# A change to a kernel

A Trainium2 kernel in Tile for eight cores. Each change is traced through the code before it is run; then its result is given, and at the end why.

## The inputs

From the reference program:

~~~python
kernel_name = 'mk_decoder_postln_d1_seqx_r8_24f122'
~~~

The reference program's inputs, by name, type and shape, before any split over the cores:

~~~text
x: bfloat16 [16, 128, 256]
ctx_512: bfloat16 [16, 128, 64]
L0_attn_Wqkv_w: bfloat16 [288, 256]
L0_attn_Wqkv_b: bfloat16 [288]
L0_attn_out_w: bfloat16 [256, 256]
L0_attn_out_b: bfloat16 [256]
L0_ffn_gate_w: bfloat16 [256, 8]
L0_ffn_base_gate_up: bfloat16 [256, 1024]
L0_ffn_base_down: bfloat16 [512, 256]
L0_ffn_expert_gate_up: bfloat16 [8, 256, 1024]
L0_ffn_expert_down: bfloat16 [8, 512, 256]
~~~

## The kernel

This version passes the check below.

~~~python
import concourse.bass as bass
import concourse.tile as tile
from concourse import mybir
from concourse.masks import make_identity
from concourse.kernels.custom_comms.mesh import tile_mesh_allgather_device
F32 = mybir.dt.float32
I32 = mybir.dt.int32
BF = mybir.dt.bfloat16
ALU = mybir.AluOpType
ACTF = mybir.ActivationFunctionType
AX = mybir.AxisListType
LIM = 1.0e25
def input_shard_spec():
    sh = ("core_a", "core_b", "hbm")
    return {"x": (sh, None, None), "ctx_512": (sh, None, None)}
def kernel(tc, ins, outs):
    nc = tc.nc
    x, ctx = ins["x"], ins["ctx_512"]
    Wqkv, bqkv = ins["L0_attn_Wqkv_w"], ins["L0_attn_Wqkv_b"]
    Wo, bo = ins["L0_attn_out_w"], ins["L0_attn_out_b"]
    gw = ins["L0_ffn_gate_w"]
    bgu, bdn = ins["L0_ffn_base_gate_up"], ins["L0_ffn_base_down"]
    egu, edn = ins["L0_ffn_expert_gate_up"], ins["L0_ffn_expert_down"]
    out = outs[0]
    NB = 2
    with (
        tc.sbuf_pool(name="const", bufs=1) as cp,
        tc.sbuf_pool(name="wt", bufs=1) as wp,
        tc.sbuf_pool(name="work", bufs=2) as sp,
        tc.sbuf_pool(name="pp", bufs=8) as ppool,
        tc.sbuf_pool(name="hp", bufs=3) as hp,
        tc.sbuf_pool(name="sgp", bufs=5) as sgp,
        tc.psum_pool(name="psm", bufs=2) as psm,
        tc.psum_pool(name="psya", bufs=1) as psya,
        tc.psum_pool(name="psyb", bufs=1) as psyb,
        tc.psum_pool(name="psx", bufs=2) as px,
    ):
        ybanks = [psya, psyb]
        wps = {}
        def bank(name):
            return px.tile([128, 4, 128], F32, name=name)
        def misc(shape, dt):
            return psm.tile(shape, dt, name="m")
        def ybank(b, shape):
            return ybanks[b].tile(shape, F32, name="y" + "ab"[b])
        wz = cp.tile([128, 224], BF, name="wz")
        nc.vector.memset(wz[:], 0.0)
        def warm(n, where="yb"):
            if where not in wps:
                wps[where] = psm.tile([128, 224], F32, name="m") if where == "m" else ybanks["ya yb".split().index(where)].tile([128, 224], F32, name=where)
            for _ in range(n):
                nc.tensor.matmul(wps[where][:], lhsT=wz[:, 0:128], rhs=wz[:], start=True, stop=True, skip_group_check=True)
            if where != "yb":
                del wps[where]
        xb = cp.tile([128, NB, 256], BF, name="xb")
        nc.scalar.dma_start(out=xb[:, 0, :], in_=x[0])
        wq_s = cp.tile([128, 2, 256], BF, name="wq_s")
        nc.sync.dma_start(out=wq_s[:], in_=Wqkv[0:256, :].rearrange("(c p) d -> p c d", p=128))
        wkv_s = cp.tile([32, 256], BF, name="wkv_s")
        nc.sync.dma_start(out=wkv_s[:], in_=Wqkv[256:288, :])
        nc.sync.dma_start(out=xb[:, 1, :], in_=x[1])
        ident = cp.tile([128, 128], BF, name="ident")
        make_identity(nc, ident[:])
        brow = cp.tile([128, 288], BF, name="brow")
        borow = cp.tile([128, 256], BF, name="borow")
        nc.vector.memset(brow[:], 0.0)
        nc.vector.memset(borow[:], 0.0)
        nc.scalar.dma_start(out=brow[0:1, :], in_=bqkv.rearrange("(o e) -> o e", o=1))
        cb_s = cp.tile([128, NB, 64], BF, name="cb_s")
        nc.sync.dma_start(out=cb_s[:], in_=ctx.rearrange("b p d -> p b d"))
        wo_s = cp.tile([128, 2, 256], BF, name="wo_s")
        nc.sync.dma_start(out=wo_s[:], in_=Wo.rearrange("(c p) d -> p c d", p=128))
        gw_s = cp.tile([128, 2, 8], BF, name="gw_s")
        nc.sync.dma_start(out=gw_s[:], in_=gw.rearrange("(c p) e -> p c e", p=128))
        nc.sync.dma_start(out=borow[0:1, :], in_=bo.rearrange("(o e) -> o e", o=1))
        gus, dns = [], []
        for e in range(9):
            g = wp.tile([128, 2, 1024], BF, name=f"gu{e}")
            d = wp.tile([128, 4, 256], BF, name=f"dn{e}")
            gs = bgu if e == 0 else egu[e - 1]
            ds = bdn if e == 0 else edn[e - 1]
            nc.sync.dma_start(out=g[:], in_=gs.rearrange("(c p) n -> p c n", p=128))
            nc.sync.dma_start(out=d[:], in_=ds.rearrange("(c p) n -> p c n", p=128))
            gus.append(g)
            dns.append(d)
        WkP = cp.tile([128, 2, 2, 128], BF, name="WkP")
        nc.vector.memset(WkP[:], 0.0)
        bkP = cp.tile([128, 2, 128], BF, name="bkP")
        nc.vector.memset(bkP[:], 0.0)
        onesr = cp.tile([128, 128], BF, name="onesr")
        nc.vector.memset(onesr[:], 0.0)
        nc.vector.memset(onesr[0:1, :], 1.0)
        cpads = []
        for b in range(NB):
            cpad = cp.tile([128, 2, 4, 128], BF, name=f"cpad{b}")
            nc.vector.memset(cpad[:], 0.0)
            cpads.append(cpad)
        vA = cp.tile([128, NB, 17], BF, name="vA")
        nc.vector.memset(vA[:], 1.0)
        vX = []
        for b in range(NB):
            v_ = cp.tile([128, 8, 9], BF, name=f"vX{b}")
            nc.vector.memset(v_[:], 1.0)
            vX.append(v_)
        mhalf = cp.tile([128, 1], F32, name="mhalf")
        nc.gpsimd.memset(mhalf[:], -0.5)
        epsc = cp.tile([128, 1], F32, name="epsc")
        nc.gpsimd.memset(epsc[:], 1e-5)
        NEG = -1.0e30
        mk = cp.tile([128, 2, 128], BF, name="mk")
        nc.gpsimd.memset(mk[:, 1, :], 0.0)
        nc.gpsimd.affine_select(out=mk[:, 1, :], in_=mk[:, 1, :], pattern=[[1, 128]],
                                compare_op=ALU.is_ge, fill=NEG, base=0, channel_multiplier=-1)
        mk01 = cp.tile([128, 128], BF, name="mk01")
        nc.gpsimd.memset(mk01[:], 1.0)
        nc.gpsimd.affine_select(out=mk01[:], in_=mk01[:], pattern=[[1, 128]],
                                compare_op=ALU.is_ge, fill=0.0, base=0, channel_multiplier=-1)
        for gi in range(2):
            nc.gpsimd.tensor_copy(
                out=bkP[:, gi, :].rearrange("p (j r) -> p j r", j=4)[:, :, gi * 16:gi * 16 + 16],
                in_=brow[:, 256:272].unsqueeze(1).to_broadcast([128, 4, 16]))
        for b in range(NB):
            for gi in range(4):
                nc.gpsimd.tensor_copy(
                    out=cpads[b][:, :, gi, :].rearrange("p c (j r) -> p c j r", j=4)[:, :, :, gi * 8:gi * 8 + 8],
                    in_=cb_s[:, b, :].rearrange("p (c j d) -> p c j d", c=2, j=4))
        for b in range(NB):
            nc.gpsimd.tensor_copy(out=vX[b][:, :, 0:8], in_=cb_s[:, b, :].rearrange("p (g d) -> p g d", g=8))
        pre = cp.tile([128, 1], F32, name="pre")
        onesf = cp.tile([128, 1], F32, name="onesf")
        nc.gpsimd.memset(onesf[:], 1.0)
        xT = cp.tile([128, 2, 256], BF, name="xT")
        WT = cp.tile([128, 2, 288], BF, name="WT")
        bT = cp.tile([128, 4], F32, name="bT")
        def prep_x(b):
            ps = misc([128, 2, 128], BF)
            for dc in range(2):
                nc.tensor.transpose(ps[:, dc, :], xb[:, b, dc * 128:(dc + 1) * 128], ident[:])
            nc.vector.tensor_copy(out=xT[:, :, b * 128:(b + 1) * 128], in_=ps[:])
        def prep_w():
            pw = []
            for dc in range(2):
                ps = px.tile([128, 288], BF, name="xf"[dc])
                for c in range(2):
                    nc.tensor.transpose(ps[:, c * 128:(c + 1) * 128], wq_s[:, c, dc * 128:(dc + 1) * 128], ident[:])
                pw.append(ps)
            yield
            for dc in range(2):
                ps = pw[dc]
                nc.tensor.transpose(ps[:, 256:288], wkv_s[:, dc * 128:(dc + 1) * 128], ident[0:32, 0:32])
                if dc == 0:
                    nc.scalar.copy(out=WT[:, 0, :], in_=ps[:])
                else:
                    nc.vector.tensor_copy(out=WT[:, 1, :], in_=ps[:])
            yield
            for gi in range(2):
                nc.vector.tensor_copy(
                    out=WkP[:, :, gi, :].rearrange("p c (j r) -> p c j r", j=4)[:, :, :, gi * 16:gi * 16 + 16],
                    in_=WT[:, :, 256:272].unsqueeze(2).to_broadcast([128, 2, 4, 16]))
        def prep_bias():
            ps = misc([128, 4], F32)
            for c in range(2):
                nc.tensor.matmul(ps[:, c:c + 1], lhsT=brow[:, c * 128:(c + 1) * 128], rhs=onesr[:, 0:1], start=True, stop=True)
            for gi in range(2):
                nc.tensor.matmul(ps[:, 2 + gi:3 + gi], lhsT=bkP[:, gi, :], rhs=onesr[:, 0:1], start=True, stop=True)
            nc.vector.tensor_copy(out=bT[:], in_=ps[:])
        qTs, kPs = [None] * NB, [None] * NB
        def project_q(b):
            tb = slice(b * 128, (b + 1) * 128)
            qT = qTs[b] = cp.tile([128, 2, 128], BF, name=f"qT{b}")
            ps = misc([128, 2, 128], F32)
            for c in range(2):
                for dc in range(2):
                    nc.tensor.matmul(ps[:, c, :], lhsT=WT[:, dc, c * 128:(c + 1) * 128], rhs=xT[:, dc, tb], start=(dc == 0), stop=(dc == 1))
            yield
            nc.vector.tensor_tensor(out=qT[:], in0=ps[:], in1=bT[:, 0:2].unsqueeze(2).to_broadcast([128, 2, 128]), op=ALU.add)
        def project_k(b):
            tb = slice(b * 128, (b + 1) * 128)
            kP = kPs[b] = cp.tile([128, 2, 128], BF, name=f"kP{b}")
            if b == 0:
                ps = [px.tile([128, 128], F32, name=n)[:] for n in "xf"]
            else:
                both = misc([128, 2, 128], F32)
                ps = [both[:, gi, :] for gi in range(2)]
            for gi in range(2):
                for dc in range(2):
                    nc.tensor.matmul(ps[gi], lhsT=WkP[:, dc, gi, :], rhs=xT[:, dc, tb], start=(dc == 0), stop=(dc == 1))
            yield
            nc.scalar.activation(out=kP[:, 0, :], in_=ps[0], func=ACTF.Identity, bias=bT[:, 2:3])
            if b == 0:
                nc.vector.tensor_scalar(out=kP[:, 1, :], in0=ps[1], scalar1=bT[:, 3:4], scalar2=None, op0=ALU.add)
            else:
                nc.scalar.activation(out=kP[:, 1, :], in_=ps[1], func=ACTF.Identity, bias=bT[:, 3:4])
        def values():
            ps = misc([128, NB, 16], F32)
            for b in range(NB):
                for dc in range(2):
                    nc.tensor.matmul(ps[:, b, :], lhsT=xT[:, dc, b * 128:(b + 1) * 128], rhs=WT[:, dc, 272:288], start=(dc == 0), stop=False)
                nc.tensor.matmul(ps[:, b, :], lhsT=onesr[:], rhs=brow[:, 272:288], start=False, stop=True)
            nc.vector.tensor_copy(out=vA[:, :, 0:16], in_=ps[:])
        mpads = [cp.tile([128, 128], BF, name=f"mpad{i}") for i in range(4)]
        sel1 = cp.tile([128, 4], F32, name="sel1")
        sel = cp.tile([128, 4, 128], BF, name="sel")
        def prep_max():
            nc.gpsimd.memset(mk[:, 0, :], 0.0)
            nc.gpsimd.affine_select(out=mk[:, 0, :], in_=mk[:, 0, :], pattern=[[-1, 128]],
                                    compare_op=ALU.is_ge, fill=NEG, base=0, channel_multiplier=1)
            for mp_ in mpads:
                nc.vector.memset(mp_[:], 0.0)
            nc.vector.tensor_reduce(out=sel1[:], in_=ident[:].rearrange("p (j r) -> p r j", j=4)[:, 0:4, :],
                                    axis=AX.X, op=ALU.add)
            nc.gpsimd.tensor_copy(out=sel[:], in_=sel1[:].unsqueeze(2).to_broadcast([128, 4, 128]))
        nblk = [0]
        def attn_block_max(qf, kf, scale, masked):
            mpad = mpads[nblk[0] % 4]
            nblk[0] += 1
            Ss = []
            for hf in range(2):
                tl = [bank("xf"[hf])[:] for _ in range(2)]
                if masked:
                    for jj in range(2):
                        nc.tensor.matmul(tl[jj], lhsT=ident[:],
                                         rhs=mk[:, 0, :].unsqueeze(1).to_broadcast([128, 4, 128]),
                                         start=True, stop=False, skip_group_check=True)
                for u in range(4):
                    for jj in range(2):
                        j = hf * 2 + jj
                        nc.tensor.matmul(tl[jj][:, u, :], lhsT=qf(j, u), rhs=kf(j, u), start=not masked, stop=True,
                                         skip_group_check=True)
                for jj in range(2):
                    j = hf * 2 + jj
                    nc.vector.tensor_reduce(out=mpad[:, 32 * j:32 * j + 4], in_=tl[jj], axis=AX.X, op=ALU.max, negate=True)
            P = []
            for hf in range(2):
                mps = misc([128, 128], BF)
                hs = slice(64 * hf, 64 * hf + 64)
                nc.tensor.transpose(mps[hs, :], mpad[:, hs], ident[:])
                mT = sp.tile([128, 128], BF, name=f"mT{hf}")
                nc.vector.tensor_copy(out=mT[hs, :], in_=mps[hs, :])
                tl = [bank("xf"[hf])[:] for _ in range(2)]
                if masked:
                    for jj in range(2):
                        nc.tensor.matmul(tl[jj], lhsT=ident[:],
                                         rhs=mk[:, 1, :].unsqueeze(1).to_broadcast([128, 4, 128]),
                                         start=True, stop=False, skip_group_check=True)
                for u in range(4):
                    for jj in range(2):
                        j = hf * 2 + jj
                        nc.tensor.matmul(tl[jj][:, u, :], lhsT=kf(j, u), rhs=qf(j, u), start=(not masked and u == 0), stop=False,
                                         skip_group_check=True)
                for u in range(4):
                    for jj in range(2):
                        j = hf * 2 + jj
                        nc.tensor.matmul(tl[jj][:, u, :], lhsT=sel[32 * j:32 * j + 32, u, :],
                                         rhs=mT[32 * j:32 * j + 32, :], start=False, stop=True,
                                         skip_group_check=True)
                for jj in range(2):
                    pt = ppool.tile([128, 4, 128], BF, name="P")
                    nc.scalar.activation(out=pt[:], in_=tl[jj], func=ACTF.Exp, scale=scale)
                    P.append(pt)
            return P
        def scores_half(hf, items, scale, mask=None):
            tl = [bank("xf"[hf])[:] for _ in range(2)]
            if mask == "pe":
                for jj in range(2):
                    nc.tensor.matmul(tl[jj], lhsT=ident[:], rhs=mk[:, 1, :].unsqueeze(1).to_broadcast([128, 4, 128]),
                                     start=True, stop=False, skip_group_check=True)
            for its in zip(items(2 * hf), items(2 * hf + 1)):
                for jj in range(2):
                    l, r, u0, n = its[jj]
                    nc.tensor.matmul(tl[jj][:, u0:u0 + n, :], lhsT=l, rhs=r, start=(mask != "pe"), stop=True, skip_group_check=True)
            P = []
            for jj in range(2):
                pt = ppool.tile([128, 4, 128], BF, name="P")
                nc.scalar.activation(out=pt[:], in_=tl[jj], func=ACTF.Exp, scale=scale)
                P.append(pt)
            return P
        def ln_agg(st, pool=True, center=None):
            mv = sp.tile([128, 2], F32, name="mv")
            nc.vector.bn_aggr(out=mv[:], in_=st)
            yield "ag"
            rs = sp.tile([128, 1], F32, name="rs")
            if pool:
                ve = sp.tile([128, 1], F32, name="ve")
                nc.vector.tensor_scalar_add(out=ve[:], in0=mv[:, 1:2], scalar1=1e-5)
                nc.gpsimd.tensor_tensor(out=rs[:], in0=ve[:], in1=mhalf[:], op=ALU.pow)
                yield "ve"
                if center is not None:
                    nc.vector.tensor_scalar(out=center[0], in0=center[1], scalar1=mv[:, 0:1], scalar2=None, op0=ALU.subtract)
            else:
                sd = sp.tile([128, 1], F32, name="sd")
                nc.scalar.activation(out=sd[:], in_=mv[:, 1:2], func=ACTF.Sqrt, bias=epsc[:])
                nc.vector.tensor_scalar(out=center[0], in0=center[1], scalar1=mv[:, 0:1], scalar2=None, op0=ALU.subtract)
                nc.vector.reciprocal(out=rs[:], in_=sd[:])
            return mv, rs
        def ln_stats(xp, pool=True, center=None):
            st = sp.tile([128, 6], F32, name="st")
            nc.vector.bn_stats(out=st[:], in_=xp)
            yield "bn"
            return (yield from ln_agg(st[:], pool, center))
        def result(g):
            while True:
                try:
                    next(g)
                except StopIteration as e:
                    return e.value
        RC = cp.tile([128, NB, 48], F32, name="RC")
        cnt = cp.tile([1, 1], I32, name="cnt")
        def check_all():
            hi = sp.tile([128, 96], F32, name="hi")
            ok = sp.tile([128, 96], F32, name="ok")
            okc = sp.tile([128, 1], F32, name="okc")
            rc = RC[:].rearrange("p b h -> p (b h)")
            nc.vector.tensor_scalar(out=hi[:], in0=rc, scalar1=LIM, scalar2=None, op0=ALU.is_le)
            nc.vector.scalar_tensor_tensor(out=ok[:], in0=rc, scalar=1.0 / LIM, in1=hi[:], op0=ALU.is_ge, op1=ALU.mult, accum_out=okc[:])
            yield
            ps = misc([1, 1], F32)
            nc.tensor.matmul(ps[:], lhsT=onesf[:, 0:1], rhs=okc[:], start=True, stop=True)
            nc.vector.tensor_copy(out=cnt[:], in_=ps[:])
        WoT = cp.tile([128, 2, 256], BF, name="WoT")
        x2Ts = [cp.tile([128, 2, 128], BF, name=f"x2T{b}") for b in range(NB)]
        xss = [cp.tile([128, 8, 2, 128], BF, name=f"xs{b}") for b in range(NB)]
        x2h = [cp.tile([128, 256], BF, name=f"x2h{b}") for b in range(NB)]
        x2l = [cp.tile([128, 256], BF, name=f"x2l{b}") for b in range(NB)]
        kX = [cp.tile([128, 2, 4, 128], BF, name=f"kX{b}") for b in range(NB)]
        def self_attn(b, safe):
            qT, kP = qTs[b], kPs[b]
            P = []
            if safe:
                def scores(hf, mask=None):
                    return scores_half(hf, lambda j: [
                        (kP[32 * j:32 * j + 32, gi, :], qT[32 * j:32 * j + 32, :, :], 2 * gi, 2) for gi in range(2)], 0.25, mask)
                def cut_off(pt):
                    nc.vector.tensor_tensor(out=pt[:], in0=pt[:], in1=mk01[:].unsqueeze(1).to_broadcast([128, 4, 128]), op=ALU.mult)
                P += scores(0, "pe" if b == 1 else None)
                yield "s1"
                P += scores(1)
                yield "s2"
                for j in range(2 * b, 4):
                    cut_off(P[j])
                    yield f"m{j}"
            else:
                P = attn_block_max(
                    lambda j, u: qT[32 * j:32 * j + 32, u % 2, :],
                    lambda j, u: kP[32 * j:32 * j + 32, u // 2, :], 0.25, True)
            pv = ybank(b, [128, 16, 17])
            for j in range(4):
                for u in range(4):
                    h = 8 * (u % 2) + 2 * j + u // 2
                    nc.tensor.matmul(pv[:, h, :], lhsT=P[j][:, u, :], rhs=vA[:, b, :], start=True, stop=True)
            yield "pv"
            rec = RC[:, b, 0:16]
            nc.vector.reciprocal(out=rec, in_=pv[:, :, 16])
            cx = sp.tile([128, 16, 16], BF, name="cx")
            nc.vector.tensor_tensor(out=cx[:], in0=pv[:, :, 0:16], in1=rec.unsqueeze(2).to_broadcast([128, 16, 16]), op=ALU.mult)
            yield "cx"
            ps = misc([128, 2, 128], BF)
            cxf = cx[:].rearrange("p h d -> p (h d)")
            for dc in range(2):
                nc.tensor.transpose(ps[:, dc, :], cxf[:, dc * 128:(dc + 1) * 128], ident[:])
            yield "t"
            cT = sp.tile([128, 2, 128], BF, name="cT")
            nc.vector.tensor_copy(out=cT[:], in_=ps[:])
            yield "ct"
            ao = ybank(b, [128, 256])
            nc.tensor.matmul(ao[:], lhsT=onesr[:], rhs=borow[:], start=True, stop=False)
            nc.tensor.matmul(ao[:], lhsT=ident[:], rhs=xb[:, b, :], start=False, stop=False)
            yield "rb"
            for dc in range(2):
                nc.tensor.matmul(ao[:], lhsT=cT[:, dc, :], rhs=WoT[:, dc, :], start=False, stop=(dc == 1))
            yield "ao"
            xm = sp.tile([128, 256], F32, name="xm")
            mv, rs = yield from ln_stats(ao[:], center=(xm[:], ao[:]))
            yield "st"
            x1b = sp.tile([128, 256], BF, name="x1b")
            nc.vector.tensor_scalar(out=x1b[:], in0=xm[:], scalar1=rs[:], scalar2=None, op0=ALU.mult)
            x1 = sp.tile([128, 256], F32, name="x1")
            nc.gpsimd.tensor_scalar(out=x1[:], in0=xm[:], scalar1=rs[:], scalar2=None, op0=ALU.mult)
            yield "x1"
            ps = misc([128, 2, 128], BF)
            for dc in range(2):
                nc.tensor.transpose(ps[:, dc, :], x1b[:, dc * 128:(dc + 1) * 128], ident[:])
            yield "xt"
            x1T = sp.tile([128, 2, 128], BF, name="x1T")
            nc.vector.tensor_copy(out=x1T[:], in_=ps[:])
            x1s[b] = (x1T, x1)
            yield "xc"
        def cross_attn(b, safe):
            x1T, x1 = x1s[b]
            pv = ybank(b, [128, 32, 9])
            xo = sp.tile([128, 256], F32, name="xo")
            xp = sp.tile([128, 256], F32, name="xp")
            st = sp.tile([128, 2, 6], F32, name="st2")
            def apply_v(c, P, js):
                for j in js:
                    for u in range(4):
                        g = 4 * c + j
                        nc.tensor.matmul(pv[:, 4 * g + u, :], lhsT=P[j][:, u, :], rhs=vX[b][:, g, :], start=True, stop=True)
            def finish(c):
                hs, cs = slice(16 * c, 16 * c + 16), slice(128 * c, 128 * c + 128)
                rec = RC[:, b, 16 + 16 * c:32 + 16 * c]
                nc.vector.reciprocal(out=rec, in_=pv[:, hs, 8])
                yield f"r{c}"
                nc.vector.tensor_tensor(out=xo[:, cs].rearrange("p (h d) -> p h d", h=16), in0=pv[:, hs, 0:8],
                                        in1=rec.unsqueeze(2).to_broadcast([128, 16, 8]), op=ALU.mult)
                yield f"o{c}"
                nc.vector.tensor_tensor(out=xp[:, cs], in0=xo[:, cs], in1=x1[:, cs], op=ALU.add)
                nc.vector.bn_stats(out=st[:, c, :], in_=xp[:, cs])
                yield f"f{c}"
            if safe:
                def scores(c, hf):
                    return scores_half(hf, lambda j: [
                        (kX[b][32 * j:32 * j + 32, c, u, :], x1T[32 * j:32 * j + 32, c, :], u, 1) for u in range(4)], 8.0 ** -0.5)
                P0 = scores(0, 0)
                yield "p1"
                P0 += scores(0, 1)
                yield "p2"
                apply_v(0, P0, (0, 1))
                yield "v1"
                P1 = scores(1, 0)
                yield "p3"
                P1 += scores(1, 1)
                yield "p4"
                apply_v(0, P0, (2, 3))
                yield "v2"
                if b == 0:
                    yield from finish(0)
                apply_v(1, P1, (0, 1))
                yield "v3"
                apply_v(1, P1, (2, 3))
                yield "v4"
                if b == 1:
                    yield from finish(0)
                yield from finish(1)
            else:
                for c in range(2):
                    P = attn_block_max(
                        lambda j, u: x1T[32 * j:32 * j + 32, c, :],
                        lambda j, u: kX[b][32 * j:32 * j + 32, c, u, :], 8.0 ** -0.5, False)
                    apply_v(c, P, range(4))
                    yield from finish(c)
            xm = sp.tile([128, 256], F32, name="xm2")
            mv, rs = yield from ln_agg(st[:], center=(xm[:], xp[:]))
            yield "ln"
            nc.vector.tensor_scalar(out=x2h[b][:], in0=xm[:], scalar1=rs[:], scalar2=None, op0=ALU.mult)
            yield "xh"
            ps = misc([128, 2, 128], BF)
            for dc in range(2):
                nc.tensor.transpose(ps[:, dc, :], x2h[b][:, dc * 128:(dc + 1) * 128], ident[:])
            nc.vector.scalar_tensor_tensor(out=x2l[b][:], in0=xm[:], scalar=rs[:], in1=x2h[b][:], op0=ALU.mult, op1=ALU.subtract)
            nc.vector.tensor_copy(out=x2Ts[b][:], in_=ps[:])
            if b == 0:
                nc.gpsimd.tensor_tensor(out=x2s[:], in0=x2h[b][:], in1=x2l[b][:], op=ALU.add)
            yield "x2T"
            ps = misc([128, 2, 128], BF)
            for dc in range(2):
                nc.tensor.transpose(ps[:, dc, :], x2l[b][:, dc * 128:(dc + 1) * 128], ident[:])
            yield "lt"
            x2lT = sp.tile([128, 2, 128], BF, name="x2lT")
            nc.vector.tensor_copy(out=x2lT[:], in_=ps[:])
            yield "x2lT"
            lg = misc([128, 8], F32)
            for dc in range(2):
                nc.tensor.matmul(lg[:], lhsT=x2Ts[b][:, dc, :], rhs=gw_s[:, dc, :], start=(dc == 0), stop=False)
            for dc in range(2):
                nc.tensor.matmul(lg[:], lhsT=x2lT[:, dc, :], rhs=gw_s[:, dc, :], start=False, stop=(dc == 1))
            yield "lg"
            m8 = sp.tile([128, 8], F32, name="m8")
            nc.vector.max(out=m8[:], in_=lg[:])
            mid = sp.tile([128, 1], F32, name="mid")
            nc.vector.tensor_scalar(out=mid[:], in0=m8[:, 0:1], scalar1=m8[:, 1:2], scalar2=-0.5, op0=ALU.add, op1=ALU.mult)
            top = sp.tile([128, 8], F32, name="top")
            nc.vector.tensor_scalar(out=top[:], in0=lg[:], scalar1=m8[:, 1:2], scalar2=0.5, op0=ALU.is_ge, op1=ALU.mult)
            yield "mid"
            wt = sp.tile([128, 8], F32, name="wt")
            nc.scalar.activation(out=wt[:], in_=lg[:], func=ACTF.Tanh, bias=mid[:])
            cmb = sp.tile([128, 8], BF, name="cmb")
            nc.vector.scalar_tensor_tensor(out=cmb[:], in0=wt[:], scalar=1.0, in1=top[:], op0=ALU.add, op1=ALU.mult)
            yield "cm"
            for hf in range(2):
                ps = misc([128, 4, 128], F32)
                for e in range(4):
                    ee = hf * 4 + e
                    nc.tensor.matmul(ps[:, e, :], lhsT=cmb[:, ee:ee + 1].to_broadcast([128, 128]), rhs=ident[:], start=True, stop=True)
                yield f"cb{hf}"
                cbT = sp.tile([128, 4, 128], BF, name="cbT")
                nc.scalar.copy(out=cbT[:], in_=ps[:])
                for e in range(4):
                    ee = hf * 4 + e
                    eng = nc.vector if ee < 3 else nc.gpsimd
                    eng.tensor_tensor(out=xss[b][:, ee, :, :], in0=x2Ts[b][:],
                                      in1=cbT[:, e, :].unsqueeze(1).to_broadcast([128, 2, 128]), op=ALU.mult)
                yield f"xs{hf}"
        x2s = cp.tile([128, 256], F32, name="x2s")
        x1s = {}
        def prep_wo():
            ps = misc([128, 2, 256], BF)
            for dc in range(2):
                for c in range(2):
                    nc.tensor.transpose(ps[:, dc, c * 128:(c + 1) * 128], wo_s[:, c, dc * 128:(dc + 1) * 128], ident[:])
            yield
            nc.vector.tensor_copy(out=WoT[:], in_=ps[:])
        def prep_ctx(b, c):
            ps = misc([128, 4, 128], BF)
            for i in range(4):
                nc.tensor.transpose(ps[:, i, :], cpads[b][:, c, i, :], ident[:])
            yield
            if b == 0:
                nc.scalar.copy(out=kX[b][:, c, :, :], in_=ps[:])
            else:
                nc.vector.tensor_copy(out=kX[b][:, c, :, :], in_=ps[:])
        mines = [cp.tile([128, 256], BF, name=f"mine{b}") for b in range(NB)]
        everys = [cp.tile([128, 8, 256], BF, name=f"every{b}") for b in range(NB)]
        def ffn(b):
            gs, us, ss, hs, y = {}, {}, {}, {}, []
            def tile(e, name):
                if b == 1 and e % 3 == 2:
                    return misc([128, 4, 128], F32)
                if b == 0 and e < 2:
                    return bank("xf"[e])
                return bank(name)
            def G(e):
                gs[e] = tile(e, "x")
                for ch in range(4):
                    for dc in range(2):
                        nc.tensor.matmul(gs[e][:, ch, :], lhsT=gus[e][:, dc, ch * 128:ch * 128 + 128], rhs=x2Ts[b][:, dc, :], start=(dc == 0), stop=(dc == 1))
            def U(e):
                us[e] = tile(e, "f")
                for ch in range(4):
                    co = 512 + ch * 128
                    for dc in range(2):
                        r = x2Ts[b][:, dc, :] if e == 0 else xss[b][:, e - 1, dc, :]
                        nc.tensor.matmul(us[e][:, ch, :], lhsT=gus[e][:, dc, co:co + 128], rhs=r, start=(dc == 0), stop=(dc == 1))
            def S(e):
                g = gs[e]
                sg = ss[e] = sgp.tile([128, 4, 128], F32, name="sg")
                nc.scalar.activation(out=sg[:], in_=g[:], func=ACTF.Silu)
            def H(e):
                h = hs[e] = hp.tile([128, 4, 128], BF, name="h")
                nc.vector.tensor_tensor(out=h[:], in0=us[e][:], in1=ss[e][:], op=ALU.mult)
            def D(e):
                if not y:
                    y.append(ybank(b, [128, 256]))
                for ch in range(4):
                    nc.tensor.matmul(y[0][:], lhsT=hs[e][:, ch, :], rhs=dns[e][:, ch, :], start=(e == 0 and ch == 0), stop=(e == 8 and ch == 3))
                if e == 7 and b == 1:
                    nc.tensor.matmul(y[0][:], lhsT=ident[:], rhs=x2h[b][:], start=False, stop=False)
                    nc.tensor.matmul(y[0][:], lhsT=ident[:], rhs=x2l[b][:], start=False, stop=False)
            def add():
                if b == 0:
                    z = sp.tile([128, 256], F32, name="z")
                    nc.vector.tensor_tensor(out=z[:], in0=y[0][:], in1=x2s[:], op=ALU.add)
                    y[0] = z
            def end():
                xm = sp.tile([128, 256], F32, name="xm3")
                z = y[0]
                mv, rs = result(ln_stats(z[:], pool=(b == 0), center=(xm[:], z[:])))
                (nc.gpsimd if b == 0 else nc.vector).tensor_scalar(out=mines[b][:], in0=xm[:], scalar1=rs[:], scalar2=None, op0=ALU.mult)
            return dict(G=G, U=U, S=S, H=H, D=D, add=add, end=end)
        def do(f, steps):
            for s in steps.split():
                f[s[0]](int(s[1:]))
        def ffn_rest(f, ahead, other=None):
            for e in range(ahead):
                do(f, f"G{e} S{e}")
            for e in range(9):
                if e + ahead < 9:
                    do(f, f"G{e + ahead} S{e + ahead}")
                do(f, f"U{e} H{e}")
                if 1 <= e < 7:
                    do(f, f"D{e - 1}")
                if e == 1 and other is not None:
                    other()
            do(f, "D6 D7 D8")
            f["add"]()
            f["end"]()
        def send(b):
            tile_mesh_allgather_device(tc, everys[b][:], mines[b][:], "R p f -> S p R f", replica_groups=[list(range(8))])
            nc.sync.dma_start(out=out.rearrange("(r b) p d -> b p r d", b=NB)[b], in_=everys[b][:])
        def send_parts(b):
            ev, mi = everys[b], mines[b]
            hs = [slice(0, 32), slice(32, 64), slice(64, 96), slice(96, 112), slice(112, 128)]
            with tc.collective(replica_groups=[list(range(8))], shared_outs=[ev[h, :, :] for h in hs], sems=5) as cc:
                inc = [cc.remote_dma_broadcast_einops(ev[h, :, :], mi[h, :], remote_sem=cc.sems[i], repeat="R p f -> S p R f")
                       for i, h in enumerate(hs)]
                for i, h in enumerate(hs):
                    cc.wait_inc(cc.sems[i], inc[i], acquire=[ev[h, :, :]])
            for i, h in enumerate(hs):
                (nc.sync, nc.scalar)[i % 2].dma_start(out=out.rearrange("(r b) p d -> b p r d", b=NB)[b, h], in_=ev[h, :, :])
        def chain(b, safe):
            yield from self_attn(b, safe)
            yield from cross_attn(b, safe)
        def run(g):
            for _ in g:
                pass
        def to(g, name=None):
            for at in g:
                if name is not None and at == name:
                    return
            assert name is None, name
        c0, c1, f0 = chain(0, True), chain(1, True), ffn(0)
        ET = mybir.EngineType
        with tc.manual_schedule(engines={ET.PE, ET.DVE, ET.Activation}):
            warm(11)
            pw = prep_w()
            next(pw)
            prep_x(0)
            next(pw)
            warm(3)
            to(pw)
            prep_bias()
            q0, k0, q1, k1 = project_q(0), project_k(0), project_q(1), project_k(1)
            to(q0)
            next(k0)
            to(k0)
            prep_x(1)
            warm(2)
            to(c0, "s1")
            values()
            to(c0, "s2")
            next(q1)
            warm(2)
            to(c0, "m0")
            to(q1)
            next(k1)
            to(c0, "m1")
            to(k1)
            wo = prep_wo()
            next(wo)
            warm(6)
            to(c0, "m3")
            to(wo)
            to(c0, "pv")
            to(c1, "s1")
            to(c1, "s2")
            to(c0, "cx")
            to(c0, "t")
            cx00 = prep_ctx(0, 0)
            next(cx00)
            to(c0, "ct")
            to(cx00)
            to(c0, "rb")
            to(c0, "ao")
            cx01 = prep_ctx(0, 1)
            to(cx01)
            warm(15)
            to(c0, "st")
            to(c1, "m2")
            to(c0, "x1")
            to(c1, "m3")
            to(c0, "xt")
            to(c1, "pv")
            warm(2, "ya")
            to(c0, "xc")
            to(c0, "p1")
            to(c0, "p2")
            to(c1, "cx")
            warm(3, "ya")
            to(c1, "t")
            to(c1, "ct")
            to(prep_ctx(1, 0))
            to(c1, "rb")
            to(c1, "ao")
            to(c0, "v1")
            to(c0, "p3")
            to(c1, "st")
            to(prep_ctx(1, 1))
            to(c0, "p4")
            to(c1, "x1")
            to(c0, "v2")
            warm(2, "m")
            to(c1, "xt")
            warm(4, "m")
            to(c0, "o0")
            to(c1, "xc")
            to(c0, "v3")
            to(c1, "p1")
            to(c0, "v4")
            to(c1, "p2")
            warm(4, "m")
            to(c0, "f1")
            to(c1, "v1")
            to(c1, "p3")
            warm(4, "m")
            to(c0, "ln")
            to(c1, "p4")
            to(c1, "v2")
            warm(2, "m")
            to(c0, "xh")
            nc.scalar.activation(out=pre[:], in_=mhalf[:], func=ACTF.Silu)
            to(c0, "x2T")
            to(c0, "lt")
            to(c0, "x2lT")
            f0["G"](0)
            to(c0, "lg")
            to(c0, "mid")
            to(c0, "cm")
            f0["U"](0)
            f0["G"](1)
            f0["S"](0)
            to(c1, "v3")
            to(c0, "cb0")
            f0["H"](0)
            to(c0, "xs0")
            f0["S"](1)
            to(c0, "cb1")
            to(c1, "v4")
            f0["G"](2)
            to(c1, "f0")
            to(c0, "xs1")
            f0["D"](0)
            f0["U"](1)
            f0["S"](2)
            f0["H"](1)
            do(f0, "G3 S3 U2")
            to(c1, "o1")
            do(f0, "H2")
            to(c1, "f1")
            do(f0, "G4 S4 D1 U3")
            to(c1, "ln")
            do(f0, "H3 D2 G5 S5 U4")
            to(c1, "xh")
            do(f0, "D3")
            to(c1, "x2T")
            do(f0, "H4 G6 S6")
            to(c1, "lt")
            do(f0, "U5")
            to(c1, "x2lT")
            check = check_all()
            next(check)
            do(f0, "H5 D4")
            to(check)
            to(c1, "lg")
            do(f0, "G7")
            to(c1, "cm")
            do(f0, "S7 U6 H6 D5")
            to(c1, "cb0")
            do(f0, "G8")
            to(c1, "xs0")
            do(f0, "U7")
            to(c1, "cb1")
            do(f0, "H7 S8 U8")
            to(c1)
            do(f0, "H8 D6 D7 D8")
            f0["add"]()
        nsafe = nc.values_load(cnt[0:1, 0:1], min_val=0, max_val=128 * 96)
        with tc.If(nsafe < 128 * 96, preferred_fallthrough_block=False) as cmp:
            prep_max()
            for b in range(NB):
                run(chain(b, False))
            for b in range(NB):
                ffn_rest(ffn(b), 1)
        with cmp.Else():
            ffn_rest(ffn(1), 2, f0["end"])
        send(0)
        send_parts(1)
~~~

## The check

Each version is built for the chip and then run in the instruction-level simulator with its race detector on. The run must end, and the outputs must be finite and agree with the reference within bounds. A version can fail by a data race, a semaphore race, a deadlock, NaN or inf, wrong values, a read of memory that it has not written, or a refusal by the build. The simulator fills memory that was never written with NaN and refuses most reads of bytes that still belong to an earlier tile. Tile gives a tile its slot at its first write; tiles of one tag take their slots in the order in which the code first writes them, while other ready work may be reordered; a deadlock over slots is found when the kernel is built.

## Change 1, to the kernel above

~~~diff
--- before.py
+++ after.py
@@ -201,15 +201,19 @@
         mpads = [cp.tile([128, 128], BF, name=f"mpad{i}") for i in range(4)]
         sel1 = cp.tile([128, 4], F32, name="sel1")
         sel = cp.tile([128, 4, 128], BF, name="sel")
+        cpad = cp.tile([128, 128], BF, name="cpad")
+        def prep_sel():
+            nc.gpsimd.memset(cpad[:], 0.0)
+            nc.gpsimd.tensor_tensor(out=sel1[:], in0=ident[:, 0:4], in1=ident[:, 32:36], op=ALU.add)
+            for j in range(2, 4):
+                nc.gpsimd.tensor_tensor(out=sel1[:], in0=sel1[:], in1=ident[:, 32 * j:32 * j + 4], op=ALU.add)
+            nc.gpsimd.tensor_copy(out=sel[:], in_=sel1[:].unsqueeze(2).to_broadcast([128, 4, 128]))
         def prep_max():
             nc.gpsimd.memset(mk[:, 0, :], 0.0)
             nc.gpsimd.affine_select(out=mk[:, 0, :], in_=mk[:, 0, :], pattern=[[-1, 128]],
                                     compare_op=ALU.is_ge, fill=NEG, base=0, channel_multiplier=1)
             for mp_ in mpads:
                 nc.vector.memset(mp_[:], 0.0)
-            nc.vector.tensor_reduce(out=sel1[:], in_=ident[:].rearrange("p (j r) -> p r j", j=4)[:, 0:4, :],
-                                    axis=AX.X, op=ALU.add)
-            nc.gpsimd.tensor_copy(out=sel[:], in_=sel1[:].unsqueeze(2).to_broadcast([128, 4, 128]))
         nblk = [0]
         def attn_block_max(qf, kf, scale, masked):
             mpad = mpads[nblk[0] % 4]
@@ -474,14 +478,36 @@
             yield "mid"
             wt = sp.tile([128, 8], F32, name="wt")
             nc.scalar.activation(out=wt[:], in_=lg[:], func=ACTF.Tanh, bias=mid[:])
-            cmb = sp.tile([128, 8], BF, name="cmb")
-            nc.vector.scalar_tensor_tensor(out=cmb[:], in0=wt[:], scalar=1.0, in1=top[:], op0=ALU.add, op1=ALU.mult)
-            yield "cm"
+            if b == 0:
+                cmb = sp.tile([128, 8], BF, name="cmb")
+                nc.vector.scalar_tensor_tensor(out=cmb[:], in0=wt[:], scalar=1.0, in1=top[:], op0=ALU.add, op1=ALU.mult)
+                yield "cm"
+            else:
+                def split(t):
+                    return t.rearrange("p (hf k gi) -> p gi hf k", hf=2, k=2)
+                nc.vector.scalar_tensor_tensor(out=cpad[:].rearrange("p (gi hf r) -> p gi hf r", gi=2, hf=2)[:, :, :, 0:2],
+                                               in0=split(wt[:]), scalar=1.0, in1=split(top[:]), op0=ALU.add, op1=ALU.mult)
+                yield "cm"
+                ps = misc([128, 128], BF)
+                nc.tensor.transpose(ps[:], cpad[:], ident[:])
+                cpT = sp.tile([128, 128], BF, name="cpT")
+                nc.vector.tensor_copy(out=cpT[:], in_=ps[:])
+                yield "cmT"
+                pss = [misc([128, 4, 128], F32) for _ in range(2)]
+                for k in range(2):
+                    for gi in range(2):
+                        for hf in range(2):
+                            r = 32 * (2 * gi + hf)
+                            nc.tensor.matmul(pss[hf][:, 2 * k + gi, :], lhsT=sel[r:r + 32, k, :], rhs=cpT[r:r + 32, :],
+                                             start=True, stop=True, skip_group_check=True)
             for hf in range(2):
-                ps = misc([128, 4, 128], F32)
-                for e in range(4):
-                    ee = hf * 4 + e
-                    nc.tensor.matmul(ps[:, e, :], lhsT=cmb[:, ee:ee + 1].to_broadcast([128, 128]), rhs=ident[:], start=True, stop=True)
+                if b == 0:
+                    ps = misc([128, 4, 128], F32)
+                    for e in range(4):
+                        ee = hf * 4 + e
+                        nc.tensor.matmul(ps[:, e, :], lhsT=cmb[:, ee:ee + 1].to_broadcast([128, 128]), rhs=ident[:], start=True, stop=True)
+                else:
+                    ps = pss[hf]
                 yield f"cb{hf}"
                 cbT = sp.tile([128, 4, 128], BF, name="cbT")
                 nc.scalar.copy(out=cbT[:], in_=ps[:])
@@ -667,6 +693,7 @@
             to(prep_ctx(1, 1))
             to(c0, "p4")
             to(c1, "x1")
+            prep_sel()
             to(c0, "v2")
             warm(2, "m")
             to(c1, "xt")
@@ -733,7 +760,9 @@
             to(c1, "lg")
             do(f0, "G7")
             to(c1, "cm")
-            do(f0, "S7 U6 H6 D5")
+            do(f0, "S7 U6 H6")
+            to(c1, "cmT")
+            do(f0, "D5")
             to(c1, "cb0")
             do(f0, "G8")
             to(c1, "xs0")
~~~

### Trace

1. The diff, hunk by hunk.
 - Hunk 1: adds the tile `cpad` [128,128] BF in pool `cp`. Adds `prep_sel`, which builds `sel1` and `sel` on GpSimd, and removes the old construction from `prep_max`.
 - Hunk 2: for b=1, replaces `cmb` and its eight broadcast matmuls with a scattered write to `cpad`, a transpose into an "m" tile, a copy to `cpT`, and eight K=32 matmuls into two "m" tiles `pss`.
 - Hunk 3: calls `prep_sel()` after `to(c1, "x1")`.
 - Hunk 4: places `to(c1, "cmT")` between H6 and D5.

2. Name `cpad`. An earlier loop binds the same Python name to tiles named `cpad0` and `cpad1`. Those stay reachable through `cpads[b]`, which is what `prep_ctx` and the GpSimd copies index. The new tile has its own name, "cpad". `chain` generators run after the rebinding, so `cpad[:]` in `cross_attn` is the new tile. No clash.

3. Does `sel1` keep its value? The old reduce summed ident[p, 32j+r] over j for r in 0..3. The new code adds `ident[:, 0:4]`, `ident[:, 32:36]`, and then columns 64:68 and 96:100. Both give 1 exactly where p%32 == r. The operands are SBUF on GpSimd, which is a legal memory for it. The chain through `sel1` is a dependency that Tile tracks.

4. Is `sel` written before every reader? `prep_sel()` is called before the If, and the new matmuls come much later, after "cmT". `attn_block_max` inside the If also reads `sel`, which is written once beforehand. The `mpads` memsets and mask plane 0 remain in `prep_max`. `cpad` is zeroed in full by `prep_sel` before the b=1 write, so the transpose reads no unwritten bytes.

5. Index mapping. `split` views expert ee = 4*hf + 2*k + gi as [gi, hf, k]. The output view puts it at cpad column 64*gi + 32*hf + k. The transpose gives cpT[32*(2gi+hf)+k, token].
 - The matmul with `sel[r:r+32, k, :]` selects row r+k and broadcasts it over 128 output partitions, into slot 2k+gi of `pss[hf]`.
 - First trip k=0, gi=0, hf=0: r=0, ee=0, slot 0.
 - Middle trip k=0, gi=1, hf=1: r=96, ee=5, slot 1 of hf 1.
 - Last trip k=1, gi=1, hf=1: r=96, row 97, ee=7, slot 3.
 - The later multiply uses e = ee - 4*hf, so the values are the same as before. The remaining 30 rows of each group are multiplied by 0, and they hold zeros.

6. Vector operand shapes. Input strides are 1, 4, 2 over counts 2, 2, 2. Output strides are 64, 32, 1. That is three free dims as written; 4 = 2*2 and 64 = 2*32, so two of them merge in each operand, which leaves two. All operands start at partition 0. This closes.

7. PSUM slots of tag "m", bufs=2. `lg` is last read by the Tanh and by the `top` operation, both issued before `cmb`/`cpad`. The transpose `ps` is read by the copy to `cpT`. `pss[0]` and `pss[1]` are then first written in that order and take the two slots, whose readers are already issued.
 - f0 has b=0 and never takes an "m" tile, since `tile` uses misc only for b==1.
 - D5 between them writes ybank 0.
 - The Activation copies free both later. No cycle over slots. SBUF growth is 256 B for `cpad` and 512 B for two `cpT`, which is small.

8. Accumulation bits. Each matmul carries start=True and stop=True, and nothing accumulates. The bank-wide clear by each start only clears bits, not data, so the four slots of a bank keep their values.

9. Which row tile writes which bank? Each `misc([128, 4, 128], F32)` is 4*128*4 = 2048 B, one whole bank. With lhsT at partitions r:r+32, the row tile is r. The issue order is:
 - k=0: r=0 to pss[0] slot 0; r=32 to pss[1] slot 0; r=64 to pss[0] slot 1; r=96 to pss[1] slot 1.
 - k=1: r=0 to pss[0] slot 2; r=32 to pss[1] slot 2; r=64 to pss[0] slot 3; r=96 to pss[1] slot 3.
 So pss[0] is written by row tiles 0 and 64, and pss[1] by row tiles 32 and 96. Every output covers 128 partitions, so all quadrants of the bank are shared.

10. Does anything order r=0 against r=64 on pss[0]? Both are TensorE instructions with no semaphore between them; only queue order stands. The Trainium skill's page "TensorE: Matmul & The Clock Gate" states that matmuls in distinct row groups run concurrently, starting about 4 ns apart, while one with N=128 streams for 53 ns or more. The third matmul therefore begins while the first is writing. In-order completion does not separate their streams.

11. Is that overlap harmless because the columns differ? The Trainium skill's page "PSUM — Partial Sum Buffer" says different row tiles cannot access one bank at the same time, that software must keep them apart, and that doing so raises a collision error at 4 or more columns. Here there are 128 columns. Disjoint slots inside the bank do not help.

12. Does the existing kernel ever do this? In `scores_half`, row tile 32*j goes only to `tl[jj]`, one bank per j. In `attn_block_max`, `sel[32 * j:32 * j + 32, u, :]` likewise writes `tl[jj]` alone. Bank reuse by another row tile comes after another engine has read it. So the new pairing is a first, and Tile supplies only queue order between two TensorE writes.

13. Remaining places. Under `not safe`, the b=1 chain repeats the same eight matmuls, with the same conflict. The `cm`/`cmT` yields match the schedule. `cpad` rewriting there touches the same columns after the transpose has read them, as tracked by Tile.

14. Weighing. Values, slots, writes before reads and operand shapes all hold. The fault is the unsynchronised pair of row tiles in one bank, met on the main path in the first three matmuls on every schedule. The forecast is a PSUM bank conflict reported as a data race. The doubt left is whether the detector follows row tiles within TensorE.

Verdict before the run: it fails with a data race (chance of passing: 17 in 100).

### Result

The version failed with a data race.

~~~text
concourse.bass_interp.WorkerRaceCondition: Worker process crashed during simulation: 1 (exit code 1), 2 (exit code 1), 3 (exit code 1), 4 (exit code 1), 5 (exit code 1), 6 (exit code 1), 7 (exit code 1), 8 (exit code 1)
Worker 1 raised bass_rust.PsumBankConflict: PSUM bank conflict (core 0): PE WRITE(m_1067) and the earlier PE WRITE(m_1067) both use PSUM bank 0, partitions 0-31, and nothing orders them: the earlier instruction is PE instruction #961 and engine PE is only synchronized with PE instructions through #951. PSUM collision: two Tensor Engine matmuls from different row tiles (stationary operands at SBUF partitions 0 and 64, tiling mode 32x128) write the same PSUM bank quadrant (partitions 0-127 and 0-127) without ordering. The PE array runs different row tiles of one tiling mode concurrently; on trn2 [cut]
Prior Instruction I-1069 :  PE Matmult wait:S[DVE_88]>=101 out=[dt.float32@m_1067_set:[[512, 128], [1, 128]]] in=[dt.bfloat16@cpT_1061_set:[[128, 32], [1, 128]], dt.bfloat16@sel_238_set:[[512, 32], [1, 128]]] start_tensor_calc=True stop_tensor_calc=True tile_size=(32, 128) tile_position=(0, 0) ldweights=False  layer=timed_kernel
Current Instruction I-1071 :  PE Matmult out=[dt.float32@m_1067_set+128:[[512, 128], [1, 128]]] in=[dt.bfloat16@cpT_1061_set+8192:[[128, 32], [1, 128]], dt.bfloat16@sel_238_set+32768:[[512, 32], [1, 128]]] start_tensor_calc=True stop_tensor_calc=True tile_size=(32, 128) tile_position=(64, 0) ldweights=False  layer=timed_kernel
Prior Instruction Traceback:
File "kernel.py", line 766, in kernel
to(c1, "cb0")
File "kernel.py", line 623, in to
for at in g:
File "kernel.py", line 618, in chain
yield from cross_attn(b, safe)
File "kernel.py", line 501, in cross_attn
nc.te
~~~

## Trying a fix

Step 10 found this fault: m_1067 is `pss[0]`, I-1069 is its `r=0` matmul into slot 0, and I-1071 its `r=64` matmul into slot 1 (+128), at k=0. `pss[1]` has the same slip with 32 and 96. Each bank needs one row tile.

~~~diff
--- before.py
+++ after.py
@@ -485,6 +485,6 @@
             else:
                 def split(t):
-                    return t.rearrange("p (hf k gi) -> p gi hf k", hf=2, k=2)
-                nc.vector.scalar_tensor_tensor(out=cpad[:].rearrange("p (gi hf r) -> p gi hf r", gi=2, hf=2)[:, :, :, 0:2],
+                    return t.rearrange("p (hf e) -> p hf e", hf=2)
+                nc.vector.scalar_tensor_tensor(out=cpad[:].rearrange("p (g r) -> p g r", g=4)[:, 0:2, 0:4],
                                                in0=split(wt[:]), scalar=1.0, in1=split(top[:]), op0=ALU.add, op1=ALU.mult)
                 yield "cm"
@@ -495,10 +495,9 @@
                 yield "cmT"
                 pss = [misc([128, 4, 128], F32) for _ in range(2)]
-                for k in range(2):
-                    for gi in range(2):
-                        for hf in range(2):
-                            r = 32 * (2 * gi + hf)
-                            nc.tensor.matmul(pss[hf][:, 2 * k + gi, :], lhsT=sel[r:r + 32, k, :], rhs=cpT[r:r + 32, :],
-                                             start=True, stop=True, skip_group_check=True)
+                for e in range(4):
+                    for hf in range(2):
+                        r = 32 * hf
+                        nc.tensor.matmul(pss[hf][:, e, :], lhsT=sel[r:r + 32, e, :], rhs=cpT[r:r + 32, :],
+                                         start=True, stop=True, skip_group_check=True)
             for hf in range(2):
                 if b == 0:
~~~

Expert 4*hf+e now sits at `cpad` column 32*hf+e, and `sel[r:r + 32, e, :]` picks it for slot e. Row tile 0 alone writes `pss[0]`, row tile 32 alone `pss[1]`, so the pairing is gone. Tiles, first-write order and the count of eight matmuls stay. The other rows are still zero. The risk is a second fault after this point that the stopped run never reached; the step from transpose to copy is unchanged. Chance of passing: 90 in 100.

The patched version passed the check.

The patched version passes, so the row-tile conflict is gone in the simulator; it was not run on a chip. The patch cures the fault: each of the two `pss` banks is now written by one row tile, and no wait was added. The sentence "Each bank needs one row tile" is stricter than the rule: a wait between the writes of different row tiles would also do. It gives up the use of four row tiles, keeping two. The transpose, the K=32 matmuls and `prep_sel` stay. The two hunks depend on each other and were tested only together. The printed code shows no other place to mend.

## Why change 1 failed

Different row tiles may not write one PSUM bank at once, even at disjoint columns, and software must order them; the Trainium skill's page "PSUM — Partial Sum Buffer" gives this rule. Before the change, each of these matmuls had its operands on all 128 partitions, so no two row tiles met. A chip would be harmed: the page reports a measured collision error at 4 or more fp32 columns, and these matmuls write 128.

The trace in hindsight. Steps 9 to 11 decided it, and they hold: step 9 listed the row tiles per bank, and its first and third writes are the reported pair; steps 10 and 11 supplied the missing order and the bank rule. Step 14's doubt, whether the detector follows row tiles, is settled by the message, which prints both tile positions. The failing run stopped on the main path, before it could reach step 13's repeat under `run(chain(b, False))`; the patched version removes the conflict there as well, since both paths share that code.

To carry over. When a change splits matmuls into row tiles (K=32 here), list for each PSUM bank the start partitions of every stationary operand that writes it: writes by two different row tiles of one tiling mode to one bank and quadrant need an ordering beyond TensorE's queue order, such as a wait, even with disjoint columns.
